# A change to a kernel

A Trainium2 kernel in raw Bass for eight cores. Each change is traced through the code before it is run; then its result is given, and at the end why.

## The inputs

From the reference program:

~~~python
kernel_name = 'mk_conv_preact_d2_conv_nchw512_ab1c07'
_drawn_inputs = setup_inputs
def setup_inputs(seed: int = 0):
    np.random.seed(seed)
    _w = jnp.asarray
    def _rec_inputs():
        import jax
        import jax.numpy as jnp
        _gk = jax.random.key(seed)
        x = -0.0002928 + 1 * jax.random.normal(jax.random.fold_in(_gk, 1), (8, 512, 32, 32), jnp.float32)
        return x
    x = _rec_inputs()
    def _L0_conv_setup():
        import jax, jax.numpy as jnp
        import numpy as np
        DIM = 512
        NUM_HEADS = 8
        KEY_DIM = 64
        VALUE_DIM = 64
        key = jax.random.key(seed)
        k1, k2, k3, k4, k5 = jax.random.split(key, 5)
        s = DIM ** (-0.5)
        x = jax.random.normal(k1, (8, DIM, 32, 32), dtype=jnp.float32)
        query_proj = jax.random.normal(k2, (NUM_HEADS, KEY_DIM, DIM), dtype=jnp.float32) * s
        key_proj = jax.random.normal(k3, (DIM, KEY_DIM), dtype=jnp.float32) * s
        value_proj = jax.random.normal(k4, (DIM, VALUE_DIM), dtype=jnp.float32) * s
        out_proj = jax.random.normal(k5, (DIM, NUM_HEADS, VALUE_DIM), dtype=jnp.float32) * s
        return {'x': x, 'query_proj': query_proj, 'key_proj': key_proj, 'value_proj': value_proj, 'out_proj': out_proj}
    _L0_conv_all = _L0_conv_setup()
    _L0_conv_in = {k: v for k, v in _L0_conv_all.items() if k in ('query_proj', 'key_proj', 'value_proj', 'out_proj', )}
    del _L0_conv_all
    def _L1_conv_setup():
        import jax, jax.numpy as jnp
        import numpy as np
        key = jax.random.key(seed)
        k1, k2, k3, k4, k5 = jax.random.split(key, 5)
        B, Cin, H, W = (64, 512, 28, 28)
        Cout, Rout, Rin, KH, KW = (512, 128, 128, 3, 3)
        scale = 0.05
        return {'x': jax.random.normal(k1, (B, Cin, H, W), dtype=jnp.float32), 'first_factor': jax.random.normal(k2, (Rin, Cin), dtype=jnp.float32) * scale, 'core_tensor': jax.random.normal(k3, (Rout, Rin, KH, KW), dtype=jnp.float32) * scale, 'last_factor': jax.random.normal(k4, (Cout, Rout), dtype=jnp.float32) * scale, 'bias': jax.random.normal(k5, (Cout,), dtype=jnp.float32) * scale}
    _L1_conv_all = _L1_conv_setup()
    _L1_conv_in = {k: v for k, v in _L1_conv_all.items() if k in ('first_factor', 'core_tensor', 'last_factor', 'bias', )}
    del _L1_conv_all
    return {
        "x": x,
        "L0_conv_query_proj": _L0_conv_in["query_proj"],
        "L0_conv_key_proj": _L0_conv_in["key_proj"],
        "L0_conv_value_proj": _L0_conv_in["value_proj"],
        "L0_conv_out_proj": _L0_conv_in["out_proj"],
        "L1_conv_first_factor": _L1_conv_in["first_factor"],
        "L1_conv_core_tensor": _L1_conv_in["core_tensor"],
        "L1_conv_last_factor": _L1_conv_in["last_factor"],
        "L1_conv_bias": _L1_conv_in["bias"],
    }
def setup_inputs(seed=0):
    import zlib
    import numpy as np
    out = dict(_drawn_inputs(seed))
    spreads = {}
    factors = {}
    for name, (base, spread) in spreads.items():
        noise = np.random.default_rng([zlib.crc32(name.encode()), seed]).standard_normal(out[name].shape)
        drawn = base * np.exp(spread * noise) if base else spread * noise
        out[name] = jnp.asarray(drawn.astype(out[name].dtype))
    for name, factor in factors.items():
        out[name] = (out[name] * factor).astype(out[name].dtype)
    return out
~~~

## The kernel

This version passes the check below. Parts that the changes do not touch are left out, as marked.

~~~python
from contextlib import ExitStack
import concourse.bass as bass
from concourse import mybir
F32 = mybir.dt.float32
F32R = mybir.dt.float32r
ALU = mybir.AluOpType
ACT = mybir.ActivationFunctionType
AX = mybir.AxisListType
P = 128
HALF = 512
EPS = 1e-5
def build_program(nc, x, kvq_w, query_w, out_w, first_w, core_w, last_w, bias_w, out):
    _, C, HGT, WID = x.shape
    N = HGT * WID
    CT = C // P
    PAIRS = 1 + query_w.shape[1]
    RANK = last_w.shape[0]
    TAPS = core_w.shape[1] // RANK
    KW = 3
    HALVES = N // HALF
    GROUP = C // 32
    KD = 64
    assert HALVES == 2 and WID == 32 and RANK == P and PAIRS * P == C and TAPS == KW * KW
    UNITS = PAIRS * HALVES
    SUBS = 2 * UNITS
    MT = N // P
    STEPS = MT // 2
    G = SUBS * STEPS
    QT = HALF // P
    LAG = 2
# ... lines 31 to 42 stand in the diff
    PIECES = [(0, HALF), (HALF, HALF // 2), (HALF + HALF // 2, HALF // 2)]
    RESULTS = len(PIECES) * CT
    LAST_WITHIN = {(1, 5): 0, (1, 8): 1, (2, 5): 4, (2, 8): 5}
    LAST_AFTER = [(), (2, 3), range(6, RESULTS)]
    ADDED_BY_POOL = (6, 7)
    STORED_BY_SYNC = [(0, 1), (1, 1), (2, 1), (3, 1), (4, 2), (8, 2), (10, 2)]
# ... lines 49 to 55 stand in the diff
            return ctx.enter_context(nc.sbuf_tensor(name, shape, dt))
        def sem(name):
            return ctx.enter_context(nc.semaphore(name))
        x1 = sb("x1", [P, CT, N])
        xh, xl = sb("xh", [P, CT, N], F32R), sb("xl", [P, CT, N], F32R)
        qa = sb("qa", [P, 2, 2, HALF], F32R)
        qb = sb("qb", [P, 2, 2, HALF], F32R)
        qs = sb("qs", [P, 2, 2, HALF], F32R)
        ka, kb = sb("ka", [P, N], F32R), sb("kb", [P, N], F32R)
        v1, v2 = sb("v1", [P, MT, P], F32R), sb("v2", [P, MT, P], F32R)
        pf = sb("pf", [P, 2, N])
        ph, pl = sb("ph", [P, 2, N], F32R), sb("pl", [P, 2, N], F32R)
        oth, otl = sb("oth", [P, CT, N], F32R), sb("otl", [P, CT, N], F32R)
        osum = sb("osum", [P, 2, HALF])
        rbc = sb("rbc", [P, 2, HALF])
        onorm = sb("onorm", [P, HALF])
        kvqh, kvql = sb("kvqh", [P, CT, 2 * P], F32R), sb("kvql", [P, CT, 2 * P], F32R)
        wqh, wql = sb("wqh", [P, PAIRS - 1, CT, P], F32R), sb("wql", [P, PAIRS - 1, CT, P], F32R)
        w1h, w1l = sb("w1h", [P, CT, P], F32R), sb("w1l", [P, CT, P], F32R)
        w2h, w2l = sb("w2h", [P, TAPS, P], F32R), sb("w2l", [P, TAPS, P], F32R)
        w3h, w3l = sb("w3h", [P, C], F32R), sb("w3l", [P, C], F32R)
        wo_raw = sb("wo_raw", [P, PAIRS, C])
        core_raw = sb("core_raw", [P, TAPS, P])
        first_raw = sb("first_raw", [P, CT, P])
        ident = sb("ident", [P, P])
# ... lines 81 to 84 left out
        nmax = sb("nmax", [P, 2, QT], F32R)
        sumt, rect = sb("sumt", [P, 2, QT]), sb("rect", [P, 2, QT])
# ... lines 87 to 89 left out
        last_raw = onorm[:]
        v_full, q_full = rbc[:, 0, :].rearrange("p (m n) -> p m n", n=KD), rbc[:, 1, :]
# ... lines 92 to 98 stand in the diff
        bounce = nc.dram_tensor("bounce", [2, HALF], F32, kind="Internal").ap()
        st = ctx.enter_context(nc.psum_tensor("st", [P, 2, 2, HALF], F32))
        ob = ctx.enter_context(nc.psum_tensor("ob", [P, 2, HALF], F32))
        ring = ctx.enter_context(nc.psum_tensor("ring", [P, 2, HALF], F32))
        st_bank = [st[:, 0, 0, :], st[:, 0, 1, :], st[:, 1, 0, :], st[:, 1, 1, :]]
# ... lines 104 to 110 stand in the diff
        kvq_loaded, wq_loaded = sem("kvq_loaded"), sem("wq_loaded")
        last_loaded, core_loaded = sem("last_loaded"), sem("core_loaded")
# ... lines 113 to 139 left out
        n1, n2 = Norm("n1", [(0, 2), (2, 4)]), Norm("n2", [(0, 1), (1, 2), (2, 3), (3, 4)])
        wq_hi, wq_lo = sem("wq_hi"), sem("wq_lo")
# ... lines 142 to 146 left out
        ring_made, max_read = sem("ring_made"), sem("max_read")
        k_lo_pool = sem("k_lo_pool")
        q0_hi, q0_copied, q0_lo = sem("q0_hi"), sem("q0_copied"), sem("q0_lo")
        q_hi, q_lo = sem("q_hi"), sem("q_lo")
        q_kept, v_kept = sem("q_kept"), sem("v_kept")
        q_spread, ql_spread = sem("q_spread"), sem("ql_spread")
        max_done, max_row = sem("max_done"), sem("max_row")
        st_made, exp_full, exp_hi = sem("st_made"), sem("exp_full"), sem("exp_hi")
        low_dve, low_pool = sem("low_dve"), sem("low_pool")
# ... lines 156 to 163 stand in the diff
        y_made, y_hi, y_lo = sem("y_made"), sem("y_hi"), sem("y_lo")
# ... lines 165 to 180 left out
        def max_tile(s, n):
            return (n % QT, n // QT) if s == 0 else (n // 2, n % 2)
        ring_items = [("queries", 0), ("queries", 1), ("max", 1, 0), ("max", 1, 1)]
# ... lines 184 to 190 stand in the diff
        counted = [("queries", 0)]
        for item in head:
# ... lines 193 to 198 left out
        def ring_bank(item):
            if item[:2] == ("max", 0):
                return first_max_bank[item[2] % 3]
            if item == ("queries", 2):
                return ob[:, 1, :]
            return ring[:, place[item] % 2, :]
# ... lines 205 to 210 left out
        def three_pass(pe, bank, hi_lo_pairs, first=True, final=True):
            last = None
            for n, (wh, wl, ah, al) in enumerate(hi_lo_pairs):
                pe.matmul(bank, wh, ah, start=(first and n == 0), stop=False)
                pe.matmul(bank, wl, ah, start=False, stop=False)
                last = pe.matmul(bank, wh, al, start=False, stop=(final and n == len(hi_lo_pairs) - 1))
# ... lines 217 to 223 stand in the diff
            return n // HALVES, half(n % HALVES)
# ... lines 225 to 234 left out
        def _(sp):
# ... lines 236 to 241 left out
            sp.dma_start(wq_raw, query_w).then_inc(wq_loaded, 16)
            sp.dma_start(last_raw, last_w).then_inc(last_loaded, 16)
            sp.dma_start(core_raw[:].rearrange("p t n -> p (t n)"), core_w).then_inc(core_loaded, 16)
            sp.dma_start(wo_raw[:], out_w).then_inc(wo_loaded, 16)
            sp.dma_start(first_raw[:], first_w).then_inc(first_loaded, 16)
# ... lines 247 to 254 stand in the diff
                    src = qs[a * 64:a * 64 + 64, u % 2, 0, :].bitcast(F32)
                    sp.dma_start(qa[0:64, u % 2, a, :].bitcast(F32), src).then_inc(q_spread, 16)
                    sp.dma_start(qa[64:128, u % 2, a, :].bitcast(F32), src).then_inc(q_spread, 16)
            def spread_queries_low(u):
                sp.wait_ge(q_lo, u)
# ... lines 260 to 265 left out
            for s in range(SUBS + 1):
# ... lines 267 to 270 left out
                if (s - 1, 3) in QUERIES_AT:
                    spread_queries_high(QUERIES_AT[s - 1, 3])
                if s + 1 < SUBS:
# ... lines 274 to 280 stand in the diff
                    sp.wait_ge(rec_done, s)
                    sp.dma_start(bounce[r:r + 1, :].rearrange("o (p c) -> (o p) c", c=QT), rect[:, r, :]
                                 ).then_inc(rec_stored, 16)
                    sp.wait_ge(rec_stored, s * 16)
                    if s == 1:
                        sp.wait_ge(v_lo, 1)
                    sp.dma_start(rbc[0:64, r, :], bounce[r:r + 1, :].to_broadcast([64, HALF])
                                 ).then_inc(rec_spread, 16)
            for n, count in STORED_BY_SYNC:
# ... lines 290 to 296 stand in the diff
        def _(pool):
# ... lines 298 to 316 left out
            def inverse_deviation(norm, b):
                t = norm.batches[b]
                pool.wait_ge(norm.var_kept, b + 1)
                pool.tensor_tensor(norm.rstd[:, t], norm.gvar[:, t], neg_half[:, t], ALU.pow
                                   ).then_inc(norm.rstd_done, 1)
            def centre(norm, c, dst):
                pool.wait_ge(norm.mean_kept, norm.batch_of(c) + 1)
                if c > 0:
                    pool.wait_ge(norm.low_pool, c)
                pool.tensor_scalar(dst, x1[:, c, half(1)], norm.neg_mean[:, c:c + 1], 1.0, ALU.add, ALU.mult
                                   ).then_inc(norm.centred_done, 1)
            def centred_low(norm, c, src):
                pool.wait_ge(norm.centred_done, c + 1)
# ... lines 330 to 335 stand in the diff
                pool.tensor_tensor(dst_lo, src, dst_hi.bitcast(F32), ALU.subtract).then_inc(lo_done, 1)
# ... lines 337 to 356 left out
            for g in range(G):
# ... lines 358 to 373 left out
                if step in OUT_WEIGHTS_AT:
                    p = OUT_WEIGHTS_AT[step]
                    pool.wait_ge(ring_made, made["queries", PAIRS + p])
                    pool.wait_ge(wo_loaded, 16)
# ... lines 378 to 394 stand in the diff
                pool.wait_ge(last_copied, i + 1)
                pool.tensor_tensor(tile, last_kept[i], tile, ALU.add).then_inc(last_pool, 1)
        @block.scalar
        def _(act):
            def hi(dst, src, s):
                act.activation(dst, src, ACT.Copy).then_inc(s, 1)
            def centred_high(norm, c, halves=range(HALVES)):
                act.wait_ge(norm.mean_kept, norm.batch_of(c) + 1)
                for j in halves:
                    act.activation(xh[:, c, half(j)], x1[:, c, half(j)], ACT.Identity,
                                   bias=norm.neg_mean[:, c:c + 1]).then_inc(norm.high_done, 1)
            def scaled_high(norm, c, dst, src):
                act.activation(dst, src, ACT.Copy, scale=norm.rstd[:, c:c + 1]).then_inc(norm.w_hi, 1)
            def queries_high(u):
                item = ("queries", u)
                act.wait_ge(ring_made, made[item])
# ... lines 411 to 419 stand in the diff
                scaled_high(n1, c, kvqh[:, c, :], kvq_raw[:, c, :])
# ... lines 421 to 444 left out
            for rows in (slice(0, KD), slice(KD, P)):
# ... lines 446 to 488 stand in the diff
                scaled_high(n2, c, w1h[:, c, :], first_raw[:, c, :])
# ... lines 490 to 506 left out
        def _(pe):
            def group_mean(norm, b, bank):
                t = norm.batches[b]
                pe.wait_ge(norm.msum_done, b + 1)
                pe.matmul(bank[:, 0:t.stop - t.start], neg_avg[:], norm.msum[:, t], start=True, stop=True
                          ).then_inc(norm.mean_made, 1)
            def variance_within(norm, b, bank):
                t = norm.batches[b]
                pe.wait_ge(norm.stat_done, t.stop * HALVES)
                pe.matmul(bank[:, 0:(t.stop - t.start) * PARTS], neg_avg[:], norm.stats[:, t, :, 2], start=True, stop=False)
            def group_variance(norm, b, bank):
                t = norm.batches[b]
                cols = bank[:, 0:(t.stop - t.start) * PARTS]
                pe.wait_ge(norm.spread_done, b + 1)
                pe.matmul(cols, neg_avg[:], norm.spread[:, t, :].rearrange("p c q -> p (c q)"), start=False, stop=True
                          ).then_inc(norm.var_made, 1)
            def ring_bank_free(item):
                if item[:2] == ("max", 0):
                    if item[2] >= 3:
                        pe.wait_ge(max_read, item[2] - 2)
                    return
                n = place[item]
                if n < 2:
                    return
                kind, *rest = ring_items[n - 2]
                if item == ("max", 1, 0):
                    pe.wait_ge(q0_lo, 2)
                elif item == ("max", 1, 1):
                    pe.wait_ge(q_kept, 1)
                elif kind == "queries":
# ... lines 537 to 543 stand in the diff
                else:
                    pe.wait_ge(n2.vsum_done, rest[0] + 1)
            def queries_tile(u, c):
                pair, j = unit_at(u)
                mm = three_pass(pe, ring_bank(("queries", u)),
# ... lines 549 to 561 left out
            def max_scores(s, n):
                item = ("max", s, n)
                ring_bank_free(item)
                if n == 0:
                    if s < 2:
                        pe.wait_ge(q0_hi, 2 * s + 1)
                    if s == 0:
                        pe.wait_ge(q0_copied, 1)
# ... lines 570 to 576 stand in the diff
                if i == 0 and g >= 2:
                    pe.wait_ge(exp_hi, g - 1)
# ... lines 579 to 592 stand in the diff
            def outputs(g, i):
                s, m = g // STEPS, 2 * (g % STEPS) + i
                bank, cols = ob[:, s % 2, :], half(i)
# ... lines 596 to 603 left out
                pe.wait_ge((low_dve, low_pool)[i], g + 1)
                mm = pe.matmul(bank, v1[:, m, :], pl[:, g % 2, cols], start=False, stop=(m == MT - 1))
# ... lines 606 to 613 stand in the diff
                pe.wait_ge(n2.w_hi, c + 1)
# ... lines 615 to 629 left out
            def warm_up(times, bank):
                for _ in range(times):
                    pe.matmul(bank, v1[:, 0, :], v1[:, 0:HALF // P, :].rearrange("p m n -> p (m n)"),
                              start=True, stop=True)
# ... lines 634 to 658 left out
            for kind, *item in head:
# ... lines 660 to 671 left out
                else:
                    pe.wait_ge(kv_kept, HALVES)
                    pe.wait_ge(max_read, 6)
# ... lines 675 to 680 stand in the diff
                if g < G and g != 1:
# ... lines 682 to 701 left out
                if (s, k) in PROJECT_AT:
                    n = PROJECT_AT[s, k]
                    ring_bank_free(("project", n))
# ... lines 705 to 710 stand in the diff
                if (s, k) in VAR_AT:
                    ring_bank_free(("var", VAR_AT[s, k]))
# ... lines 713 to 754 stand in the diff
                if c == 0:
# ... lines 756 to 789 left out
        def _(dve):
            def lo(dst, full, high, s):
                return dve.tensor_tensor(dst, full, high.bitcast(F32), ALU.subtract).then_inc(s, 1)
            def statistics(norm, n):
                c, j = n // HALVES, n % HALVES
                dve.bn_stats(norm.stats[:, c, 2 * j:2 * j + 2, :].rearrange("p a b -> p (a b)"),
                             x1[:, c, half(j)]).then_inc(norm.stat_done, 1)
# ... lines 797 to 810 left out
            def variance(norm, b, bank):
                t = norm.batches[b]
                dve.wait_ge(norm.var_made, b + 1)
                dve.tensor_reduce(norm.vsum[:, t],
                                  bank[:, 0:(t.stop - t.start) * PARTS].rearrange("p (c q) -> p c q", q=PARTS),
                                  AX.X, ALU.add).then_inc(norm.vsum_done, 1)
                dve.wait_ge(norm.vsum_done, b + 1)
                dve.tensor_scalar(norm.gvar[:, t], norm.vsum[:, t], -float(PARTS) / N, EPS, ALU.mult, ALU.add
                                  ).then_inc(norm.var_kept, 1)
            def centred_low(norm, c, j=0):
                dve.wait_ge(norm.high_done, 2 * c + j + 1)
                dve.scalar_tensor_tensor(xl[:, c, half(j)], x1[:, c, half(j)], norm.neg_mean[:, c:c + 1],
                                         xh[:, c, half(j)].bitcast(F32), ALU.add, ALU.subtract
                                         ).then_inc(norm.low_dve, 1)
            def scaled_low(norm, c, dst, src, high):
                dve.wait_ge(norm.rstd_done, norm.batch_of(c) + 1)
                dve.wait_ge(norm.w_hi, c + 1)
                dve.scalar_tensor_tensor(dst, src, norm.rstd[:, c:c + 1], high.bitcast(F32), ALU.mult, ALU.subtract
                                         ).then_inc(norm.w_lo, 1)
            def first_weights_low(c):
                scaled_low(n1, c, kvql[:, c, :], kvq_raw[:, c, :], kvqh[:, c, :])
            def queries_low(u):
                dve.wait_ge(q_hi, u)
# ... lines 834 to 844 stand in the diff
                lo(zl[:, start:start + length], z_bank[p][:, 0:length], zh[:, start:start + length], z_lo)
            def reduce_max(s, n):
                item = ("max", s, n)
                dve.wait_ge(ring_made, made[item])
# ... lines 849 to 852 left out
                                  negate=True).then_inc(max_read, 1)
# ... lines 854 to 860 stand in the diff
                dve.wait_ge(exp_hi, g + 1)
                if g >= 2:
                    dve.wait_ge(av_made, g - 1)
# ... lines 864 to 900 left out
            first_queries_low(0)
# ... lines 902 to 907 stand in the diff
                    ahead = ahead_tiles(s, k)
# ... lines 909 to 916 left out
                    if (s, k) == (0, 1):
# ... lines 918 to 936 stand in the diff
                        if t == 0:
                            dve.wait_ge(last_lo, 1)
# ... lines 939 to 948 stand in the diff
                        dve.wait_ge(ring_made, made["project", n])
                        dve.tensor_tensor(x1[:, c, cols], ring_bank(("project", n)), x1[:, c, cols], ALU.add
                                          ).then_inc(x1_done, 1)
# ... lines 952 to 957 left out
                    if (s, k) in SPREAD_AT:
# ... lines 959 to 1006 stand in the diff
                lo(yl[rows], y_bank[j].rearrange("p (r w) -> p r w", w=WID), yh[rows], y_lo)
            dve.wait_ge(bias_loaded, 16)
            z_low(0)
            for n in ADDED_BY_DVE:
                p, c, tile, bank = result(n)
# ... lines 1012 to 1027 left out
    core = np.asarray(L1_conv_core_tensor)
# ... lines 1029 to 1047 left out
~~~

## The check

Each version is built for the chip and then run in the instruction-level simulator with its race detector on. The run must end, and the outputs must be finite and agree with the reference within bounds. A version can fail by a data race, a semaphore race, a deadlock, NaN or inf, wrong values, a read of memory that it has not written, or a refusal by the build. The simulator fills memory that was never written with NaN and refuses most reads of bytes that still belong to an earlier tile.

## Change 1, to the kernel above

~~~diff
--- before.py
+++ after.py
@@ -31,12 +31,18 @@
     PARTS = 2 * HALVES
     PADW, PADH = WID + 2, HGT + 2
     ROWS = HALF // WID
+    BLK = HALF // 2
+    BROKEN = SUBS - 2
     QUERIES_AT = {(2 * u - 3, 3): u for u in range(3, UNITS)}
-    PROJECT_AT = {(13, 2): 0, (14, 0): 1, (14, 2): 2, (15, 0): 3}
-    STATS_AT = {(13, 3): 0, (14, 1): 1, (14, 3): 2, (15, 1): 3}
-    MSUM_AT = {(14, 1): 0, (15, 1): 1}
-    MEAN_AT, SPREAD_AT = {(14, 3): 0, (15, 3): 1}, {(14, 3): 0, (15, 3): 1}
-    VAR_AT, GVAR_AT = {(15, 1): 0, (16, 0): 1}, {(15, 1): 0, (16, 0): 1}
+    PROJECT_AT = {(12, 2): 0, (13, 0): 1, (13, 2): 2, (14, 0): 3}
+    PARTIAL_AT = {(15, 0): 4, (15, 1): 5}
+    STATS_AT = {(12, 3): 0, (13, 1): 1, (13, 3): 2, (14, 1): 3}
+    MSUM_AT = {(13, 1): 0, (14, 1): 1}
+    MEAN_AT, SPREAD_AT = {(13, 2): 0, (14, 2): 1}, {(13, 2): 0, (14, 2): 1}
+    VAR_AT, GVAR_AT = {(13, 3): 0, (14, 3): 1}, {(13, 3): 0, (14, 3): 1}
+    FACTOR_HIGH_AT, PIXELS_HIGH_AT = {(14, 3): 0, (15, 1): 1}, {(14, 3): [(0, 0)], (15, 0): [(0, 1), (1, 0)], (15, 1): [(1, 1)]}
+    FINISHED_LOW_AT = {(15, 0): 0, (15, 1): 1}
+    CENTRE_AT, CENTRED_LOW_AT = {(14, 3): 0, (15, 1): 1}, {(15, 0): 0, (15, 2): 1}
     OUT_WEIGHTS_AT = {(2 * p + 6, 0): p for p in range(PAIRS)}
     CORE_WEIGHTS_AT = {(0, 3): 0, (1, 1): 1, (1, 3): 2}
     LAST_WEIGHTS_AT = (0, 1)
@@ -49,7 +55,7 @@
     Z_LOW_AFTER = {1: 1, 5: 2}
     ADDED_BY_DVE = [n for n in range(RESULTS) if n not in ADDED_BY_POOL]
     WARM_BEFORE_MEAN, WARM_BEFORE_VARIANCE, WARM_BEFORE_PRODUCTS = (12, 4), 4, 2
-    WARM_BEFORE_LAST_VARIANCE, WARM_BEFORE_FIRST_FACTOR = 2, 1
+    WARM_BEFORE_FIRST_FACTOR = 2
     ctx = ExitStack()
     with ctx:
         def sb(name, shape, dt=F32):
@@ -92,7 +98,9 @@
         kv_full = osum[:].rearrange("p a b -> p (a b)")
         centred = osum[:, 0, :]
         last_kept = [pf[:, 0, 0:HALF // 2], pf[:, 0, HALF // 2:HALF]]
-        rect_wide = pf[:, 1, HALF:HALF + QT * KD].rearrange("p (t n) -> p t n", t=QT)
+        rect_wide = [core_raw[:, i * QT // 2:(i + 1) * QT // 2, :].rearrange("p a b -> p (a b)").rearrange(
+            "p (t n) -> p t n", t=QT) for i in range(2)]
+        late_centred, onorm_late = wo_raw[:, 0:CT - 1, :], wo_raw[:, PAIRS - 1, :]
         yh = ph[:].rearrange("p a b -> p (a b)")[:, 0:PADH * PADW].rearrange("p (r w) -> p r w", w=PADW)
         yl = pl[:].rearrange("p a b -> p (a b)")[:, 0:PADH * PADW].rearrange("p (r w) -> p r w", w=PADW)
         zh, zl = oth[:, 0, :], otl[:, 0, :]
@@ -104,7 +112,8 @@
         kv_bank = st_bank[0:2]
         v_bank = ob[:, 0, :].rearrange("p (m n) -> p m n", n=KD)
         first_max_bank = [st_bank[2], st_bank[3], ob[:, 0, :]]
-        sums_bank, rec_bank = ob[:, 0, :].rearrange("p (t n) -> p t n", t=QT), ob[0:KD, 1, :]
+        sums_bank = ob[:, 0, :].rearrange("p (t n) -> p t n", t=QT)
+        rec_bank = [ob[0:KD, 0, :], ob[0:KD, 1, :]]
         y_bank, z_bank = [ob[:, 0, :], ob[:, 1, :]], [*st_bank[0:2], ring[:, 0, :]]
         last_bank = [st_bank[2], st_bank[3], ob[:, 0, :], ob[:, 1, :]]
         x_loaded = [sem(f"x{c}_loaded") for c in range(CT)]
@@ -156,8 +165,8 @@
         av_made, o_kept = sem("av_made"), sem("o_kept")
         sums_turned, rec_done = sem("sums_turned"), sem("rec_done")
         rec_stored, rec_spread = sem("rec_stored"), sem("rec_spread")
-        last_sums_turned, last_rec_wide, last_rec_spread = (
-            sem(n) for n in ("last_sums_turned", "last_rec_wide", "last_rec_spread"))
+        late_sums, late_rec_wide, late_rec_spread = (
+            sem(n) for n in ("late_sums", "late_rec_wide", "late_rec_spread"))
         o_norm, o_hi, o_lo = sem("o_norm"), sem("o_hi"), sem("o_lo")
         op_made, x1_done = sem("op_made"), sem("x1_done")
         y_zeroed = sem("y_zeroed")
@@ -184,7 +193,8 @@
         for s in range(SUBS + 1):
             for k in range(STEPS):
                 ring_items += [("max",) + item for item in ahead_tiles(s, k)]
-                for kind, at in (("queries", QUERIES_AT), ("project", PROJECT_AT), ("mean", MEAN_AT), ("var", VAR_AT)):
+                for kind, at in (("queries", QUERIES_AT), ("project", PROJECT_AT), ("partial", PARTIAL_AT),
+                                 ("mean", MEAN_AT), ("var", VAR_AT)):
                     if (s, k) in at:
                         ring_items.append((kind, at[s, k]))
         place = {item: n for n, item in enumerate(ring_items)}
@@ -217,7 +227,23 @@
             return last
         def unit_slot(t, u):
             pair, j = unit_at(u)
-            return t[:, pair, :].rearrange("p (r c) -> p r c", r=2)[:, :, j * (HALF // 2):(j + 1) * (HALF // 2)]
+            return t[:, pair, half(j)]
+        def late_slot(t, i):
+            return t[:, PAIRS - 1, HALF + i * BLK:HALF + (i + 1) * BLK]
+        def pixels(t):
+            return t.rearrange("p (b c r) -> p b r c", b=2, r=2)
+        def tokens(t):
+            return t.rearrange("p (b r c) -> p b r c", b=2, r=2)
+        def max_rows(s):
+            return 16 * (s + max(0, s - BROKEN))
+        def sub_queries(t, rows, s):
+            if s < BROKEN:
+                return t[rows, (s // 2) % 2, s % 2, :]
+            return t[rows, (s // 2) % 2, :, (s % 2) * BLK:(s % 2 + 1) * BLK]
+        def max_queries(s, t):
+            if s < BROKEN:
+                return qa[:, (s // 2) % 2, s % 2, t::QT]
+            return qa[:, (s // 2) % 2, t // 2, (s % 2) * BLK + t % 2:(s % 2 + 1) * BLK:2]
         def half(j):
             return slice(j * HALF, (j + 1) * HALF)
         def piece(n):
@@ -247,8 +273,12 @@
             sp.dma_start(bias_col[:], bias_w).then_inc(bias_loaded, 16)
             def max_to_row(s):
                 sp.wait_ge(max_done, s + 1)
-                sp.dma_start(qb[64:65, (s // 2) % 2, s % 2, :].bitcast(F32), nmax[:, s % 2, :].bitcast(F32)
-                             ).then_inc(max_row, 16)
+                row = sub_queries(qb, slice(KD, KD + 1), s).bitcast(F32)
+                if s < BROKEN:
+                    sp.dma_start(row, nmax[:, s % 2, :].bitcast(F32)).then_inc(max_row, 16)
+                else:
+                    for a in range(2):
+                        sp.dma_start(row[:, a, :], nmax[:, s % 2, 2 * a:2 * a + 2].bitcast(F32)).then_inc(max_row, 16)
             def spread_queries_high(u):
                 sp.wait_ge(q_hi, u)
                 for a in range(2):
@@ -274,7 +304,7 @@
                     max_to_row(s + 1)
                 if (s - 1, 3) in QUERIES_AT:
                     spread_queries_low(QUERIES_AT[s - 1, 3])
-                if 1 <= s < SUBS:
+                if 1 <= s <= BROKEN:
                     r = (s - 1) % 2
                     sp.wait_ge(o_kept, s)
                     sp.dma_start(sumt[:, r, :], osum[64:65, r, :]).then_inc(sums_turned, 16)
@@ -290,7 +320,7 @@
                 sp.wait_ge(last_done, ADDED_BY_DVE.index(n + count - 1) + 1)
                 store(sp, n, count)
             sp.wait_ge(out_stored, (len(STORED_BY_SYNC) + 1) * 16)
-            sp.wait_ge(max_row, SUBS * 16)
+            sp.wait_ge(max_row, max_rows(SUBS))
             sp.wait_ge(q_spread, (UNITS - 1) * 64)
             sp.wait_ge(ql_spread, (UNITS - 1) * 32)
         @block.gpsimd
@@ -330,6 +360,10 @@
                 pool.wait_ge(norm.high_done, 2 * c + 2)
                 pool.tensor_tensor(xl[:, c, half(1)], src, xh[:, c, half(1)].bitcast(F32), ALU.subtract
                                    ).then_inc(norm.low_pool, 1)
+            def centre_late(c):
+                pool.wait_ge(n2.mean_kept, c + 1)
+                pool.tensor_scalar(late_centred[:, c, :], x1[:, c, half(1)], n2.neg_mean[:, c:c + 1], 1.0,
+                                   ALU.add, ALU.mult).then_inc(n2.centred_done, 1)
             def split(dst_hi, dst_lo, src, hi_done, lo_done, n):
                 pool.tensor_scalar(dst_hi, src, 1.0, 0.0, ALU.mult, ALU.add).then_inc(hi_done, 1)
                 pool.wait_ge(hi_done, n)
@@ -378,17 +412,18 @@
                     split(*query_weights(p), wo_raw[:, p, :].rearrange("p (t n) -> p t n", t=CT), wo_hi, wo_lo, p + 1)
                 if step in GVAR_AT:
                     inverse_deviation(n2, GVAR_AT[step])
+                if step in CENTRE_AT:
+                    centre_late(CENTRE_AT[step])
+                if step in CENTRED_LOW_AT:
+                    c = CENTRED_LOW_AT[step]
+                    centred_low(n2, c, late_centred[:, c, :])
             pool.wait_ge(av_made, G)
             for y in (yh, yl):
                 pool.memset(y[:, 0::PADH - 1, :].bitcast(F32), 0.0).then_inc(y_zeroed, 1)
                 pool.memset(y[:, 1:PADH - 1, 0::PADW - 1].bitcast(F32), 0.0).then_inc(y_zeroed, 1)
-            inverse_deviation(n2, 1)
-            for c in range(2):
-                centre(n2, c, pf[:, 1, 0:HALF])
-                centred_low(n2, c, pf[:, 1, 0:HALF])
-            centre(n2, 2, pf[:, 1, 0:HALF])
+            centre_late(2)
             inverse_deviation(n2, 2)
-            centred_low(n2, 2, pf[:, 1, 0:HALF])
+            centred_low(n2, 2, late_centred[:, 2, :])
             inverse_deviation(n2, 3)
             for i, n in enumerate(ADDED_BY_POOL):
                 _, _, tile, _ = result(n)
@@ -411,9 +446,9 @@
                 if u > 2:
                     act.wait_ge(q_lo, u - 2)
                     act.wait_ge(q_spread, (u - 2) * 64)
-                hi(qs[:, u % 2, 0, :], ring_bank(item), q_hi)
+                hi(tokens(qs[:, u % 2, 0, :]), pixels(ring_bank(item)), q_hi)
             def first_queries_high(a, rows):
-                hi(qa[rows, 0, a, :], ring_bank(("queries", 0))[a * 64:a * 64 + 64], q0_hi)
+                hi(tokens(qa[rows, 0, a, :]), pixels(ring_bank(("queries", 0))[a * 64:a * 64 + 64]), q0_hi)
             def first_weights_high(c):
                 act.wait_ge(kvq_loaded, 16)
                 act.wait_ge(n1.rstd_done, n1.batch_of(c) + 1)
@@ -446,43 +481,50 @@
                 first_queries_high(1, rows)
             queries_high(1)
             act.wait_ge(n1.w_lo, CT)
-            hi(q_full, ring_bank(("queries", 1)), q_kept)
+            hi(tokens(q_full), pixels(ring_bank(("queries", 1))), q_kept)
             act.wait_ge(v_turned, 1)
             hi(v1[:, :, 0:KD], v_bank, v_hi)
             hi(v_full, v_bank, v_kept)
             queries_high(2)
-            for s in range(SUBS + 3):
+            def keep_outputs(s):
+                act.wait_ge(av_made, (s + 1) * STEPS)
+                if s >= 2:
+                    act.wait_ge(o_norm, s - 1)
+                hi(osum[:, s % 2, :], ob[:, s % 2, :], o_kept)
+            for s in range(SUBS):
                 for k in range(STEPS):
                     g = s * STEPS + k
-                    if s < SUBS:
-                        act.wait_ge(st_made, g + 1)
-                        if g == 0:
-                            act.wait_ge(wq_lo, CT)
-                        if g >= 2:
-                            act.wait_ge(low_dve, g - 1)
-                            act.wait_ge(low_pool, g - 1)
-                        scores = st[:, g % 2, :, :].rearrange("p a b -> p (a b)")
-                        act.activation(pf[:, g % 2, :], scores, ACT.Exp).then_inc(exp_full, 1)
-                        if g >= 2:
-                            act.wait_ge(av_made, g - 1)
-                        act.activation(ph[:, g % 2, :], scores, ACT.Exp).then_inc(exp_hi, 1)
+                    if k == 2 and s >= 1:
+                        keep_outputs(s - 1)
+                    act.wait_ge(st_made, g + 1)
+                    if g == 0:
+                        act.wait_ge(wq_lo, CT)
+                    if g >= 2:
+                        act.wait_ge(low_dve, g - 1)
+                        act.wait_ge(low_pool, g - 1)
+                    scores = st[:, g % 2, :, :].rearrange("p a b -> p (a b)")
+                    act.activation(pf[:, g % 2, :], scores, ACT.Exp).then_inc(exp_full, 1)
+                    if g >= 2:
+                        act.wait_ge(av_made, g - 1)
+                    act.activation(ph[:, g % 2, :], scores, ACT.Exp).then_inc(exp_hi, 1)
                     if (s, k) in QUERIES_AT:
                         queries_high(QUERIES_AT[s, k])
-                    if k == 2 and 1 <= s <= SUBS:
-                        act.wait_ge(av_made, s * STEPS)
-                        if s >= 3:
-                            act.wait_ge(o_norm, s - 2)
-                        hi(osum[:, (s - 1) % 2, :], ob[:, (s - 1) % 2, :], o_kept)
-                    if k == 3 and s >= 3 and s % 2 == 1 and s - 2 < SUBS:
+                    if (s >= 3 and s % 2 == 1 and k == 3 and s < SUBS - 1) or (s, k) == (SUBS - 1, 2):
                         u = (s - 2) // 2
                         act.wait_ge(o_norm, 2 * (u + 1))
-                        hi(unit_slot(oth, u), onorm[:].rearrange("p (r c) -> p r c", r=2), o_hi)
-                    if (s, k) == (SUBS, 3):
+                        hi(unit_slot(oth, u), onorm[:], o_hi)
+                    if (s, k) in FACTOR_HIGH_AT:
+                        c = FACTOR_HIGH_AT[s, k]
                         act.wait_ge(first_loaded, 16)
-                        for c in range(2):
-                            act.wait_ge(n2.rstd_done, c + 1)
-                            scaled_high(n2, c, w1h[:, c, :], first_raw[:, c, :])
-                            centred_high(n2, c)
+                        act.wait_ge(n2.rstd_done, c + 1)
+                        scaled_high(n2, c, w1h[:, c, :], first_raw[:, c, :])
+                    for c, j in PIXELS_HIGH_AT.get((s, k), ()):
+                        centred_high(n2, c, (j,))
+            act.wait_ge(o_norm, SUBS - 1)
+            hi(late_slot(oth, 0), onorm_late[:, 0:BLK], o_hi)
+            keep_outputs(SUBS - 1)
+            act.wait_ge(o_norm, SUBS)
+            hi(late_slot(oth, 1), onorm_late[:, BLK:HALF], o_hi)
             for c in range(2, CT):
                 centred_high(n2, c)
                 act.wait_ge(n2.rstd_done, c + 1)
@@ -537,7 +579,7 @@
                     pe.wait_ge(q_lo, rest[0])
                 elif kind == "max":
                     pe.wait_ge(max_read, 2 * QT * rest[0] + rest[1] + 1)
-                elif kind == "project":
+                elif kind in ("project", "partial"):
                     pe.wait_ge(x1_done, rest[0] + 1)
                 elif kind == "mean":
                     pe.wait_ge(n2.mean_kept, rest[0] + 1)
@@ -570,7 +612,7 @@
                     if s >= 2:
                         pe.wait_ge(q_spread, s // 2 * 64)
                 t, j = max_tile(s, n)
-                pe.matmul(ring_bank(item), qa[:, (s // 2) % 2, s % 2, t::QT],
+                pe.matmul(ring_bank(item), max_queries(s, t),
                           ka[:, half(j)], start=True, stop=True).then_inc(ring_made, 1)
             def scores(g, i):
                 s, m = g // STEPS, 2 * (g % STEPS) + i
@@ -579,14 +621,14 @@
                 if i == 0 and g == 0:
                     pe.wait_ge(kb_done, HALVES)
                 bank = st[:, g % 2, i, :]
-                pe.matmul(bank, ka[:, m * P:(m + 1) * P], qa[:, (s // 2) % 2, s % 2, :], start=True, stop=False)
+                pe.matmul(bank, ka[:, m * P:(m + 1) * P], sub_queries(qa, slice(0, P), s), start=True, stop=False)
                 if i == 0 and g % STEPS == 0:
                     if s < 2:
                         pe.wait_ge(q0_lo, s + 1)
                     else:
                         pe.wait_ge(ql_spread, s // 2 * 32)
-                    pe.wait_ge(max_row, (s + 1) * 16)
-                mm = pe.matmul(bank, kb[0:65, m * P:(m + 1) * P], qb[0:65, (s // 2) % 2, s % 2, :],
+                    pe.wait_ge(max_row, max_rows(s + 1))
+                mm = pe.matmul(bank, kb[0:65, m * P:(m + 1) * P], sub_queries(qb, slice(0, KD + 1), s),
                                start=False, stop=True)
                 if i == 1:
                     mm.then_inc(st_made, 1)
@@ -606,8 +648,7 @@
                 if i == 1:
                     mm.then_inc(av_made, 1)
             def project_out(n, bank, pairs):
-                c, r = n // 2, n % 2
-                tok = slice(r * HALF + c * P, r * HALF + (c + 1) * P)
+                tok = slice(n * P, (n + 1) * P)
                 return three_pass(pe, bank, [(oth[:, p, tok], otl[:, p, tok], *query_weights(p))
                                              for p in pairs], pairs[0] == 0, pairs[-1] == PAIRS - 1)
             def first_factor_tile(c):
@@ -675,6 +716,22 @@
                     for m in range(MT):
                         mm = pe.transpose(v_bank[:, m, :], kv_full[KD:P, m * P:(m + 1) * P], ident[KD:P, KD:P])
                     mm.then_inc(v_turned, 1)
+            def late_bank(n):
+                return ring_bank(("partial", n)) if n < 6 else st_bank[n - 6]
+            def late_denominators(i):
+                pe.wait_ge(o_kept, BROKEN + i + 1)
+                if i == 1:
+                    pe.wait_ge(o_norm, SUBS - 1)
+                for t in range(QT):
+                    mm = pe.matmul(sums_bank[:, t, 0:1], osum[:, i, t * P:(t + 1) * P], ident[:, KD:KD + 1],
+                                   start=True, stop=True)
+                mm.then_inc(late_sums, 1)
+            def late_reciprocals(i):
+                pe.wait_ge(late_rec_wide, i + 1)
+                for t in range(QT):
+                    mm = pe.matmul(rec_bank[i][:, t * P:(t + 1) * P], rect_wide[i][:, t, :], ident[:],
+                                   start=True, stop=True)
+                mm.then_inc(late_rec_spread, 1)
             for g in range(G + LAG):
                 s, k = g // STEPS, g % STEPS
                 ahead = ahead_tiles(s, k)
@@ -705,6 +762,19 @@
                     pe.wait_ge(o_lo, PAIRS)
                     pe.wait_ge(wo_lo, PAIRS)
                     project_out(n, ring_bank(("project", n)), range(PAIRS)).then_inc(ring_made, 1)
+                if (s, k) in PARTIAL_AT:
+                    n = PARTIAL_AT[s, k]
+                    ring_bank_free(("partial", n))
+                    pe.wait_ge(o_lo, PAIRS + 2)
+                    project_out(n, ring_bank(("partial", n)), range(2))
+                if (s, k) == (SUBS - 1, 2):
+                    late_denominators(0)
+                if (s, k) == (SUBS - 1, 3):
+                    late_reciprocals(0)
+                if (s, k) == (SUBS, 0):
+                    pe.wait_ge(o_lo, PAIRS + 3)
+                    for n in (4, 5):
+                        project_out(n, late_bank(n), range(2, 3))
                 if (s, k) in MEAN_AT:
                     ring_bank_free(("mean", MEAN_AT[s, k]))
                     group_mean(n2, MEAN_AT[s, k], ring_bank(("mean", MEAN_AT[s, k])))
@@ -713,42 +783,31 @@
                     variance_within(n2, VAR_AT[s, k], ring_bank(("var", VAR_AT[s, k])))
                     group_variance(n2, VAR_AT[s, k], ring_bank(("var", VAR_AT[s, k])))
             def last_pair(n):
-                project_out(n, st_bank[n % 4], range(PAIRS - 1, PAIRS)).then_inc(op_made, 1)
-            pe.wait_ge(o_lo, UNITS - 1)
-            pe.wait_ge(exp_hi, G)
-            project_out(4, st_bank[0], range(PAIRS - 1))
-            pe.wait_ge(o_kept, SUBS)
-            for t in range(QT):
-                mm = pe.transpose(sums_bank[:, t, 0:KD], osum[KD:P, 1, t * P:(t + 1) * P], ident[KD:P, KD:P])
-            mm.then_inc(last_sums_turned, 1)
-            project_out(5, st_bank[1], range(PAIRS - 1))
-            pe.wait_ge(last_rec_wide, 1)
-            for t in range(QT):
-                mm = pe.matmul(rec_bank[:, t * P:(t + 1) * P], rect_wide[:, t, :], ident[:], start=True, stop=True)
-            mm.then_inc(last_rec_spread, 1)
-            project_out(6, st_bank[2], range(PAIRS - 1))
-            project_out(7, st_bank[3], range(1))
+                project_out(n, late_bank(n), range(PAIRS - 1, PAIRS)).then_inc(op_made, 1)
             pe.wait_ge(o_lo, UNITS)
             last_pair(4)
             last_pair(5)
-            project_out(7, st_bank[3], range(1, PAIRS - 1))
+            late_denominators(1)
+            pe.wait_ge(exp_hi, G)
+            project_out(6, late_bank(6), range(2))
+            late_reciprocals(1)
+            project_out(6, late_bank(6), range(2, PAIRS - 1))
+            project_out(7, late_bank(7), range(1))
+            group_mean(n2, 2, st_bank[2])
+            variance_within(n2, 2, st_bank[3])
+            pe.wait_ge(o_lo, UNITS + 1)
             last_pair(6)
+            project_out(7, late_bank(7), range(1, PAIRS - 1))
+            group_variance(n2, 2, st_bank[3])
             last_pair(7)
-            pe.wait_ge(n2.vsum_done, 2)
-            group_mean(n2, 2, ring[:, 0, :])
-            variance_within(n2, 2, ring[:, 1, :])
             first_factor_tile(0)
-            group_variance(n2, 2, ring[:, 1, :])
+            group_mean(n2, 3, ring[:, 0, :])
+            variance_within(n2, 3, ring[:, 1, :])
             first_factor_tile(1)
-            pe.wait_ge(n2.mean_kept, 3)
-            group_mean(n2, 3, ring[:, 0, :])
-            pe.wait_ge(n2.vsum_done, 3)
-            variance_within(n2, 3, ring[:, 1, :])
-            warm_up(WARM_BEFORE_LAST_VARIANCE, st_bank[3])
             group_variance(n2, 3, ring[:, 1, :])
+            first_factor_tile(2)
             warm_up(WARM_BEFORE_FIRST_FACTOR, st_bank[3])
-            for c in range(2, CT):
-                first_factor_tile(c)
+            first_factor_tile(3)
             def last_factor(n):
                 p, c, _, bank = result(n)
                 w, pixels = slice(c * P, (c + 1) * P), slice(PIECES[p][0], sum(PIECES[p]))
@@ -834,11 +893,11 @@
                 dve.wait_ge(q_lo, u - 1)
                 if u > 2:
                     dve.wait_ge(ql_spread, (u - 2) * 32)
-                lo(qs[:, u % 2, 1, :], ring_bank(("queries", u)), qs[:, u % 2, 0, :], q_lo)
+                lo(tokens(qs[:, u % 2, 1, :]), pixels(ring_bank(("queries", u))), tokens(qs[:, u % 2, 0, :]), q_lo)
             def first_queries_low(a):
                 rows = slice(a * KD, a * KD + KD)
                 dve.wait_ge(q0_hi, 2 * a + 1)
-                lo(qb[0:KD, 0, a, :], ring_bank(("queries", 0))[rows], qa[rows, 0, a, :], q0_lo)
+                lo(tokens(qb[0:KD, 0, a, :]), pixels(ring_bank(("queries", 0))[rows]), tokens(qa[rows, 0, a, :]), q0_lo)
             def z_low(p):
                 start, length = PIECES[p]
                 dve.wait_ge(z_hi, p + 1)
@@ -854,7 +913,7 @@
             def join_max(s):
                 dve.wait_ge(max_read, 2 * QT * (s + 1))
                 if s >= 2:
-                    dve.wait_ge(max_row, (s - 1) * 16)
+                    dve.wait_ge(max_row, max_rows(s - 1))
                 dve.tensor_reduce(nmax[:, s % 2, :], nmax2[:], AX.X, ALU.min).then_inc(max_done, 1)
             def low(g):
                 dve.wait_ge(exp_full, g + 1)
@@ -902,6 +961,26 @@
             first_queries_low(1)
             reduce_max(1, 0)
             reduce_max(1, 1)
+            def finished_low(c):
+                scaled_low(n2, c, w1l[:, c, :], first_raw[:, c, :], w1h[:, c, :])
+                centred_low(n2, c)
+            def late_reciprocal(i):
+                dve.wait_ge(late_sums, i + 1)
+                dve.reciprocal(rect[:, i, :], sums_bank[:, :, 0]).then_inc(rec_done, 1)
+                dve.wait_ge(rec_done, BROKEN + i + 1)
+                dve.tensor_copy(rect_wide[i], rect[:, i, :].rearrange("p (t n) -> p t n", n=1).to_broadcast([P, QT, KD])
+                                ).then_inc(late_rec_wide, 1)
+            def late_normalised(i):
+                dve.wait_ge(late_rec_spread, i + 1)
+                for a in range(2):
+                    mm = dve.tensor_tensor(onorm_late[a * KD:(a + 1) * KD, i * BLK:(i + 1) * BLK],
+                                           osum[0:KD, i, a * BLK:(a + 1) * BLK], rec_bank[i][:, a * BLK:(a + 1) * BLK],
+                                           ALU.mult)
+                mm.then_inc(o_norm, 1)
+            def late_low(i):
+                dve.wait_ge(o_hi, UNITS + i)
+                dve.tensor_tensor(late_slot(otl, i), onorm_late[:, i * BLK:(i + 1) * BLK],
+                                  late_slot(oth, i).bitcast(F32), ALU.subtract).then_inc(o_lo, 1)
             for s in range(SUBS + 1):
                 for k in range(STEPS):
                     g = s * STEPS + k
@@ -918,19 +997,12 @@
                         queries_low(2)
                     if (s, k) in QUERIES_AT:
                         queries_low(QUERIES_AT[s, k])
-                    if k == 2 and s >= 4 and s % 2 == 0 and (s - 4) // 2 < UNITS - 1:
-                        u = (s - 4) // 2
+                    if (k == 2 and s >= 4 and s % 2 == 0 and s < SUBS) or (s, k) == (SUBS - 1, 3):
+                        u = (s - 4) // 2 if s < SUBS - 1 else UNITS - 2
                         dve.wait_ge(o_hi, u + 1)
-                        dve.tensor_tensor(unit_slot(otl, u), onorm[:].rearrange("p (r c) -> p r c", r=2),
-                                          unit_slot(oth, u).bitcast(F32), ALU.subtract).then_inc(o_lo, 1)
-                    if (s, k) == (SUBS, 2):
-                        dve.wait_ge(last_sums_turned, 1)
-                        dve.reciprocal(rect[:, 1, :], sums_bank[:, :, 0]).then_inc(rec_done, 1)
-                        dve.wait_ge(rec_done, SUBS)
-                        dve.wait_ge(low_pool, G)
-                        dve.tensor_copy(rect_wide, rect[:, 1, :].rearrange("p (t n) -> p t n", n=1).to_broadcast([P, QT, KD])
-                                        ).then_inc(last_rec_wide, 1)
-                    if k == 2 and 2 <= s < SUBS + 1:
+                        dve.tensor_tensor(unit_slot(otl, u), onorm[:], unit_slot(oth, u).bitcast(F32), ALU.subtract
+                                          ).then_inc(o_lo, 1)
+                    if k == 2 and 2 <= s < SUBS:
                         t = s - 2
                         rows = slice((t % 2) * 64, (t % 2) * 64 + 64)
                         dve.wait_ge(rec_spread, (t + 1) * 16)
@@ -939,10 +1011,13 @@
                         if t % 2 == 0 and t >= 2:
                             dve.wait_ge(o_hi, t // 2)
                             dve.wait_ge(o_lo, t // 2)
-                        dve.tensor_tensor(onorm[rows, :].rearrange("p (r c) -> p c r", r=2),
-                                          osum[0:64, t % 2, :].rearrange("p (c r) -> p c r", r=2),
-                                          rbc[0:64, t % 2, :].rearrange("p (c r) -> p c r", r=2),
-                                          ALU.mult).then_inc(o_norm, 1)
+                        dve.tensor_tensor(onorm[rows, :], osum[0:64, t % 2, :], rbc[0:64, t % 2, :], ALU.mult
+                                          ).then_inc(o_norm, 1)
+                    if (s, k) == (SUBS - 1, 2):
+                        late_reciprocal(0)
+                    if (s, k) == (SUBS, 0):
+                        late_normalised(0)
+                        late_low(0)
                     if (s, k) in PROJECT_AT:
                         n = PROJECT_AT[s, k]
                         c, cols = piece(n)
@@ -959,48 +1034,44 @@
                         spreads(n2, SPREAD_AT[s, k], ring_bank(("mean", SPREAD_AT[s, k])))
                     if (s, k) in GVAR_AT:
                         variance(n2, GVAR_AT[s, k], ring_bank(("var", GVAR_AT[s, k])))
-                    if k == 3 and 1 <= s < SUBS:
+                    if (s, k) in FINISHED_LOW_AT:
+                        finished_low(FINISHED_LOW_AT[s, k])
+                    if k == 3 and 1 <= s <= BROKEN:
                         t = s - 1
                         dve.wait_ge(sums_turned, (t + 1) * 16)
                         if t >= 2:
                             dve.wait_ge(rec_stored, (t - 1) * 16)
                         dve.reciprocal(rect[:, t % 2, :], sumt[:, t % 2, :]).then_inc(rec_done, 1)
-            def finished_low(c):
-                scaled_low(n2, c, w1l[:, c, :], first_raw[:, c, :], w1h[:, c, :])
-                centred_low(n2, c)
-            finished_low(0)
-            dve.wait_ge(last_rec_spread, 1)
-            dve.tensor_tensor(onorm[KD:P, :].rearrange("p (r c) -> p c r", r=2),
-                              osum[0:KD, 1, :].rearrange("p (c r) -> p c r", r=2),
-                              rec_bank.rearrange("p (c r) -> p c r", r=2), ALU.mult).then_inc(o_norm, 1)
-            finished_low(1)
-            dve.wait_ge(o_hi, UNITS)
-            dve.tensor_tensor(unit_slot(otl, UNITS - 1), onorm[:].rearrange("p (r c) -> p r c", r=2),
-                              unit_slot(oth, UNITS - 1).bitcast(F32), ALU.subtract).then_inc(o_lo, 1)
             def add_attention(n):
                 c, cols = piece(n)
                 dve.wait_ge(op_made, n - 3)
-                dve.tensor_tensor(x1[:, c, cols], st_bank[n % 4], x1[:, c, cols], ALU.add).then_inc(x1_done, 1)
-            for n in (4, 5):
-                add_attention(n)
+                dve.tensor_tensor(x1[:, c, cols], late_banks[n - 4], x1[:, c, cols], ALU.add).then_inc(x1_done, 1)
+            def late_statistics(n):
                 dve.wait_ge(x1_done, n + 1)
                 statistics(n2, n)
+            late_banks = [ring_bank(("partial", 4)), ring_bank(("partial", 5)), st_bank[0], st_bank[1]]
+            add_attention(4)
+            late_reciprocal(1)
+            add_attention(5)
+            late_statistics(4)
+            late_normalised(1)
+            late_statistics(5)
+            late_low(1)
             mean_sum(n2, 2)
-            for n in (6, 7):
-                add_attention(n)
-            spreads(n2, 2, ring[:, 0, :])
-            for n in (6, 7):
-                dve.wait_ge(x1_done, n + 1)
-                statistics(n2, n)
+            spreads(n2, 2, st_bank[2])
+            add_attention(6)
+            late_statistics(6)
+            variance(n2, 2, st_bank[3])
+            centred_low(n2, 2)
+            add_attention(7)
+            late_statistics(7)
             mean_sum(n2, 3)
-            variance(n2, 2, ring[:, 1, :])
+            scaled_low(n2, 2, w1l[:, 2, :], first_raw[:, 2, :], w1h[:, 2, :])
             spreads(n2, 3, ring[:, 0, :])
-            scaled_low(n2, 2, w1l[:, 2, :], first_raw[:, 2, :], w1h[:, 2, :])
             variance(n2, 3, ring[:, 1, :])
-            centred_low(n2, 2)
             centred_low(n2, 3)
+            centred_low(n2, 3, 1)
             scaled_low(n2, 3, w1l[:, 3, :], first_raw[:, 3, :], w1h[:, 3, :])
-            centred_low(n2, 3, 1)
             for j in range(HALVES):
                 dve.wait_ge(y_hi, j + 1)
                 rows = (slice(None), slice(1 + ROWS * j, 1 + ROWS * (j + 1)), slice(1, 1 + WID))
~~~

### Trace

1. Hunks in order.
- Schedule tables: projections, statistics, mean and variance move about one sub earlier. New PARTIAL_AT, FACTOR/PIXELS/CENTRE tables; BLK=256, BROKEN=14.
- `rect_wide` moves to `core_raw`; `late_centred` and `onorm_late` live in `wo_raw`.
- `rec_bank` becomes ob 0 and ob 1; the `late_*` semaphores replace the `last_*` ones.
- Ring items gain "partial". Token order changes through `tokens`/`pixels`. Subs 14 and 15 take both heads for 256 tokens each.
- sync: two row DMAs per broken sub; reciprocal DMAs stop at s=14.
- Pool: late centring inside the loop.
- scalar: `keep_outputs`, earlier high parts. PE: partial projections, late denominators. vector: late normalisation and a new tail order.

2. Is the token permutation consistent? `pixels` sends bank column b*256+c*2+r to token b*256+r*128+c. Tile n covers tokens n*128 onward. With n=4j+2b+r, partition p holds pixel 512j+256b+2p+r, and the old slice selected that same set for c=n//2, r=n%2. `qs`, `q_full`, `qa` and `qb` all get the same view. It agrees.

3. Are the broken subs' maxima placed properly? For t=3, `max_queries` takes head 1, tokens blk+1, blk+3, up to blk+255, which is 128 columns. The DMA of `nmax[:, s%2, 2:4]` flattens as 2p+(t%2) into 256 places of row a=1. The score moving operand is [P,2,256] against a flat 512-column bank. `variance_within` already passes a three-dimensional moving operand against a flat bank, so the form is accepted.

4. `max_row` counts: 14 subs give 224, sub 14 ends at 256, sub 15 at 288. `max_rows(14)=224`, `max_rows(15)=256`, `max_rows(16)=288`. Can sub 15's DMAs satisfy the 256 wait? They need `max_done` 16, whose tiles the PE issues ahead during sub 14; the exact place of `ahead_tiles` is left out, but it is not changed. `join_max(15)` waits 224, which covers sub 13, the last user of nmax slot 1. Sub 15 writes block 1 of row 64 while sub 14 reads block 0, so the bytes are disjoint.

5. `o_norm`, `o_hi`, `o_lo` counts. Normalisation at (s,2), s=2..15, gives 14, then 15 and 16 late. `o_hi`: s=3,5..13 give 6, (15,2) gives 7, late 8 and 9. `o_lo`: s=4..14 give 6, (15,3) gives 7, late 8 and 9. PE waits are 4 for tiles 0..3, 6 for pairs 0 and 1, 7 for pair 2, 8 for tiles 4 and 5 and 9 for 6 and 7. Each covers the columns read: late block 0 is columns 512..767, tiles 4 and 5.

6. Does (15,2)/(15,3) deadlock? PE `late_denominators(0)` waits `o_kept` 15. scalar `keep_outputs(14)` stands before its wait on `st_made` for g=62 and needs `av_made` 60, made at PE step (15,1), and `o_norm` 13. vector (15,2) normalises t=13 (`rec_spread` 224, supplied by sync at s=14), then waits `late_sums` 1. PE (15,3) waits `late_rec_wide` 1. scalar (15,2) needs `o_norm` 14, given before `late_reciprocal(0)`. PE (16,0) waits `o_lo` 7 from vector (15,3). No edge points back.

7. Banks ob 0 and 1. Sums go to ob 0 after `o_kept` 15; vector reads them before `late_rec_wide`; then PE overwrites ob 0 with reciprocals. `late_denominators(1)` waits `o_kept` 16 and `o_norm` 15, which is after `late_normalised(0)` has read ob 0. `late_reciprocals(1)` writes ob 1 after `keep_outputs(15)`. Sub 15 accumulates only in ob 1. Each group there is a single start/stop matmul, so cleared written-bits harm nothing.

8. Is the sum right? `osum[:, i, tokens]` against `ident[:, 64:65]` picks row 64. Rows 65..127 come from `v1`'s full-width product, which earlier code transposed as well. The lines writing those columns of `v1` are left out; unwritten ones would already have been refused as reads in the unchanged `outputs` matmuls. The factor is zero there.

9. Ring banks. The last items are var 1, partial 4, partial 5. Partial 5 waits through kind "var" for `vsum_done` 2, from (14,3). Two successive items have opposite parity, and no item follows. Their groups therefore stay open undisturbed until `last_pair`. `group_mean(n2,3,ring[:,0])` waits `msum_done` 4, after both additions. Start flags: `range(2)` starts, `range(2,3)` neither, `range(3,4)` stops. Tiles 6 and 7 cover pairs once each: {0,1},{2},{3} and {0},{1,2},{3}.

10. st banks in the tail. `exp_hi` 64 precedes every write to st 0..3. Mean 2 uses st 2 and variance 2 uses st 3, and tile 7 is in st 1. `warm_up` on st 3 comes after `msum_done` 4, which follows `variance(n2,2)` on vector.

11. Reused SBUF. `rect_wide` in `core_raw`: Pool's reads are in subs 0 and 1. vector's write at (15,2) follows scalar waits on `low_pool` far later; Pool's queue is strict FIFO. `late_centred` is written by Pool, which also did the last reads, and Pool's own wait for `wo_hi` 4 in the split at (12, 0) covers them. `onorm_late` (slot 3) was read at (12,0); PE waits `wo_lo` 4 before project 0, which vector awaits. rect slots: `rec_stored` 224 precedes the spread that vector awaited.

12. Statistics in the loop. Project 0, 1 at (12,2), (13,0); stats (12,3), (13,1); msum (13,1); mean (13,2); var (13,3). For c=1: (13,2), (14,0), stats (13,3), (14,1), msum (14,1), mean (14,2), var (14,3). Each producer stands no later than its consumer. Project 0 needs `wo_lo` 4 from Pool (12,0), which needs unit 7's queries of (11,3).

13. High parts: `high_done` order is (0,0),(0,1),(1,0),(1,1), matching 2c+j+1. Pool (15,0) needs 2, from scalar (15,0); (15,2) needs 4, from (15,1). `xh`'s last query reads were at (11,3). `w_hi` and `rstd_done` order also hold.

14. Tail walk: vector add 4, `late_reciprocal(1)` (`o_kept` 16 needs `o_norm` 15, not 16), add 5, `late_normalised(1)`, `late_low(1)` (`o_hi` 9 after `o_norm` 16), msum 3, spreads 2, add 6, variance 2 after pairs 1 and 2 of PE's tile 7. Then `centred_low(2)` needs `high_done` 5, from `mean_kept` 3. Mean 4 and variance 4 follow PE's `first_factor_tile` 0 and 1, whose inputs exist. The `low_dve` total stays 5. The waits inside `first_factor_tile` are partly left out. No cycle appears.

15. `late_normalised` takes one SBUF and one PSUM input, and only its second instruction increments; the vector queue is strict FIFO and that completion covers the first. The riskiest access is PE's reuse of ob 0 for the second denominators, closed by `pe.wait_ge(o_norm, SUBS - 1)`. No fault was found in the printed lines; the forecast is a pass, with residual risk in the omitted ones.

Verdict before the run: it passes the check (chance of passing: 84 in 100).

### Result

The version failed with a data race.

~~~text
PsumBankConflict: PSUM bank conflict (core 0): PE WRITE(ring) and the earlier DVE READ(ring) both use PSUM bank 6, partitions 0-31, and nothing orders them: the earlier instruction is DVE instruction #268 and engine PE is only synchronized with DVE instructions through #267.
Prior Instruction I-3652 : DVE TensorTensor out=[dt.float32@n2_dm_set:[[16, 128], [1, 4]]] in=[dt.float32@n2_stats_set+1:[[48, 128], [3, 4]], dt.float32@ring_set:[[1024, 128], [1, 1], [0, 4]]] op=AluOpType.add  update:S[n2_dev_done]++1
Current Instruction I-2493 :  PE Matmult wait:S[n2_mean_kept]>=1 out=[dt.float32@ring_set:[[1024, 128], [1, 512]]] in=[dt.float32r@ka_set+512:[[1024, 128], [1, 512]], dt.float32r@qa_set+1280:[[2048, 128], [2, 128]]] start_tensor_calc=True stop_tensor_calc=True tile_size=(128, 128) tile_position=(0, 0)  update:S[ring_made]++1
~~~

## Trying a fix

The message sets a PE write of `ring` against DVE instruction #268, the `TensorTensor` that reads `ring` and raises `n2_dev_done`. The matmul's operands, `ka_set+512` and `qa_set+1280` with step 2, make it tile 1 of sub 15, `max_scores(15, 1)`. Its `ring_bank_free` takes the "mean" arm, because the item two places earlier is mean 0, and waits only for `n2_mean_kept` 1. That count covers DVE through #267. The deviation, likely inside the left-out body of `spreads`, reads the bank once more afterwards. `MEAN_AT` moved from (14, 3) to (13, 2), so a max tile now follows mean 0 in its bank. A repair needs a count raised after that read: `n2.spread_done`, which `group_variance` already awaits per batch. Placed in the arm, it also serves mean 1, whatever item follows. No other printed bank reuse rests on `mean_kept`.

~~~diff
--- before.py
+++ after.py
@@ -583,5 +583,5 @@
                     pe.wait_ge(x1_done, rest[0] + 1)
                 elif kind == "mean":
-                    pe.wait_ge(n2.mean_kept, rest[0] + 1)
+                    pe.wait_ge(n2.spread_done, rest[0] + 1)
                 else:
                     pe.wait_ge(n2.vsum_done, rest[0] + 1)
~~~

The squared spread needs the deviation, so its count orders the bank's second read before the PE write. The count rises once per batch, as the waits in `group_variance` show, and the vector work behind it needs nothing from PE beyond the mean already issued, so no cycle should arise. The batch 1 increment needs a later PE mean, so the wait for 1 is safe. The remaining risk is a second fault in the rescheduled tail or the late halves, hidden by this one. Chance of passing: 77 in 100.

The patched version passed the check.

The run confirms that waiting for `n2.spread_done` closes the reported conflict; the patched version was not run on a chip. The patch cures the fault and keeps the whole change. PE now waits for the spread count, not only for the last read of the bank. That this count follows the read, that the spread is squared and needs the deviation, and that the vector work behind it needs nothing more from PE are guesses at the left-out body of `spreads`. The pass fits them. The wait for mean 1 was not tested alone.

## Why change 1 failed

The rule is that PE may rewrite a PSUM bank and quadrant that another engine reads only when some wait, direct or through other engines, orders the write after the last read. A count for an earlier result taken from the same bank does not release it by itself.

The kernel before the change has the same weak line. There mean 0 stands at (14, 3) and is followed by project 3 and var 0; the later schedule and its other waits likely protected it.

A chip would be exposed too (not run). The Trainium skill's PSUM page says that a TensorE write and a VectorE read of one bank and quadrant at once raise `PSUM_COLLISION`, and that the reader mostly gets wrong data.

The trace in hindsight. The verdict before the first run was wrong. Step 9 treated the ring banks but followed only the last items: "The last items are var 1, partial 4, partial 5." It tested the "var" branch of `ring_bank_free` and not the "mean" branch, although `MEAN_AT` had moved. Step 12 checked only that each producer stands no later than its consumer, and not who takes the bank next. Step 4 placed the tiles of sub 15 in sub 14. The message shows that tile 1 takes the bank two places after mean 0 of (13, 2), and with var 0 at (13, 3) and project 3 at (14, 0) that is possible only if at least one tile of sub 15 is issued in sub 13.

The unchecked assumption was that `mean_kept` releases the bank. The printed call `spreads(n2, SPREAD_AT[s, k], ring_bank(("mean", SPREAD_AT[s, k])))` hands that bank to DVE for the spread, while Pool and scalar wait for `mean_kept` to read `neg_mean` from SBUF. That should have raised the question whether the spread reads the bank after the mean is kept. Step 15 named the reuse of bank ob 0 as the riskiest access, which was not where the failure lay. The patched version changes only the wait that step 9 passed over.

To carry over. When a schedule change moves an item within a rotating PSUM ring, check for each moved item which item now takes its bank two places later, and that the wait there, or another wait before the write, orders it after the last read of the bank and not merely after an earlier result taken from it.
